# Second attention's table and weight loads issued during the first attention, with the residual input awaited at its use

A Trainium2 kernel in raw Bass, reviewed for correctness before it was run.

## The reference

~~~python
import numpy as np
import jax
import jax.numpy as jnp
def _softmax(x, axis=-1):
    return jax.nn.softmax(x, axis=axis)
def _gelu(x):
    return jax.nn.gelu(x, approximate=True)
def _silu(x):
    return jax.nn.silu(x)
def _sigmoid(x):
    return jax.nn.sigmoid(x)
def _layernorm(x, axis=-1, eps=1e-05):
    m = jnp.mean(x, axis=axis, keepdims=True)
    v = jnp.var(x, axis=axis, keepdims=True)
    return (x - m) / jnp.sqrt(v + eps)
def _scatter_add(tgt, idx, src, axis=0):
    return tgt.at[idx].add(src)
def _segment_sum(src, seg, n):
    return jax.ops.segment_sum(src, seg, n)
kernel_name = 'mk_adaln_attn_ffn_d1_seqx_r4_4112a3'
def setup_inputs(seed: int=0):
    np.random.seed(seed)
    _w = jnp.asarray
    def _rec_inputs():
        import jax
        import jax.numpy as jnp
        _rk = jax.random.key(seed)
        x = 7.22e-05 + 1 * jax.random.normal(jax.random.fold_in(_rk, 1), (8, 256, 512), jnp.float32)
        _lenS = 256 - jax.random.randint(jax.random.fold_in(_rk, 7), (8,), 0, max(1, 256 // 4) + 1, jnp.int32)
        _lenS2 = 256 - jax.random.randint(jax.random.fold_in(_rk, 8), (8,), 0, max(1, 256 // 4) + 1, jnp.int32)
        cond_2048 = jax.random.bernoulli(jax.random.fold_in(_rk, 11), 0.8975, (8, 512)).astype(jnp.float32)
        return (x, cond_2048)
    x, cond_2048 = _rec_inputs()
    def _L0_cond_setup():
        import jax, jax.numpy as jnp
        import numpy as np
        import math
        D_MODEL = 256
        NUM_HEAD = 16
        NEG_INF = -1e+30
        key = jax.random.key(seed)
        k_x, k_m, k_q, k_k, k_v = jax.random.split(key, 5)
        B, C, T = (4, D_MODEL, 512)
        x = jax.random.normal(k_x, (B, C, T), dtype=jnp.float32)
        mask = (jax.random.uniform(k_m, (B, T)) < 0.9).astype(jnp.float32)
        limit = math.sqrt(6.0 / (C + C))
        Wq = jax.random.uniform(k_q, (C, C), minval=-limit, maxval=limit, dtype=jnp.float32)
        Wk = jax.random.uniform(k_k, (C, C), minval=-limit, maxval=limit, dtype=jnp.float32)
        Wv = jax.random.uniform(k_v, (C, C), minval=-limit, maxval=limit, dtype=jnp.float32)
        b = jnp.zeros((1,), dtype=jnp.float32)
        return {'x': x, 'mask': mask, 'Wq': Wq, 'Wk': Wk, 'Wv': Wv, 'b': b}
    _L0_cond_all = _L0_cond_setup()
    _L0_cond_in = {k: v for k, v in _L0_cond_all.items() if k in ('Wq', 'Wk', 'Wv', 'b')}
    del _L0_cond_all
    def _L0_attn_setup():
        import jax, jax.numpy as jnp
        import numpy as np
        import math
        NUM_HEADS = 16
        HEAVY_RATIO = 0.1
        RECENT_RATIO = 0.1
        ROPE_THETA = 10000.0
        def _rotate_half(x):
            d = x.shape[-1]
            return jnp.concatenate([-x[..., d // 2:], x[..., :d // 2]], axis=-1)
        def _rope(q, k, seq_len, head_dim, dtype):
            inv_freq = 1.0 / ROPE_THETA ** (jnp.arange(0, head_dim, 2, dtype=jnp.float32) / head_dim)
            pos = jnp.arange(seq_len, dtype=jnp.float32)
            freqs = pos[:, None] * inv_freq[None, :]
            emb = jnp.concatenate([freqs, freqs], axis=-1)
            cos = jnp.cos(emb).astype(dtype)[None, None]
            sin = jnp.sin(emb).astype(dtype)[None, None]
            q = q * cos + _rotate_half(q) * sin
            k = k * cos + _rotate_half(k) * sin
            return (q, k)
        key = jax.random.key(seed)
        ks = jax.random.split(key, 5)
        b, s, h = (1, 512, 512)
        return {'hidden_states': jax.random.normal(ks[0], (b, s, h), dtype=jnp.float32), 'Wq': jax.random.normal(ks[1], (h, h), dtype=jnp.float32) * 0.02, 'Wk': jax.random.normal(ks[2], (h, h), dtype=jnp.float32) * 0.02, 'Wv': jax.random.normal(ks[3], (h, h), dtype=jnp.float32) * 0.02, 'Wo': jax.random.normal(ks[4], (h, h), dtype=jnp.float32) * 0.02}
    _L0_attn_all = _L0_attn_setup()
    _L0_attn_in = {k: v for k, v in _L0_attn_all.items() if k in ('Wq', 'Wk', 'Wv', 'Wo')}
    del _L0_attn_all
    def _L0_cond2_setup():
        import jax, jax.numpy as jnp
        import numpy as np
        B, T, D = (16, 128, 512)
        key = jax.random.key(seed)
        k0, k1, k2, k3 = jax.random.split(key, 4)
        scale = 1.0 / np.sqrt(D)
        return {'initial_state': jax.random.normal(k0, (B, D), jnp.float32), 'inputs': jax.random.normal(k1, (B, T, D), jnp.float32), 'W_ih': jax.random.normal(k2, (D, 3 * D), jnp.float32) * scale, 'W_hh': jax.random.normal(k3, (D, 3 * D), jnp.float32) * scale, 'b_ih': jnp.zeros((3 * D,), jnp.float32), 'b_hh': jnp.zeros((3 * D,), jnp.float32)}
    _L0_cond2_all = _L0_cond2_setup()
    _L0_cond2_in = {k: v for k, v in _L0_cond2_all.items() if k in ('W_ih', 'W_hh', 'b_ih', 'b_hh')}
    del _L0_cond2_all
    def _L0_ffn_setup():
        import jax, jax.numpy as jnp
        import numpy as np
        E, TOP_K, D, H = (8, 2, 512, 352)
        B, S = (2, 512)
        key = jax.random.key(seed)
        ks = jax.random.split(key, 8)
        x = jax.random.normal(ks[0], (B, S, D), dtype=jnp.float32)
        gate_w = jax.random.normal(ks[1], (E, D), dtype=jnp.float32) * (1.0 / np.sqrt(D))
        gate_b = jax.random.normal(ks[2], (E,), dtype=jnp.float32) * 0.01
        bias = jnp.zeros((E,), dtype=jnp.float32)
        w1 = jax.random.normal(ks[3], (E, H, D), dtype=jnp.float32) * (1.0 / np.sqrt(D))
        b1 = jax.random.normal(ks[4], (E, H), dtype=jnp.float32) * 0.01
        w2 = jax.random.normal(ks[5], (E, D, H), dtype=jnp.float32) * (1.0 / np.sqrt(H))
        b2 = jax.random.normal(ks[6], (E, D), dtype=jnp.float32) * 0.01
        return {'x': x, 'gate_w': gate_w, 'gate_b': gate_b, 'bias': bias, 'w1': w1, 'b1': b1, 'w2': w2, 'b2': b2}
    _L0_ffn_all = _L0_ffn_setup()
    _L0_ffn_in = {k: v for k, v in _L0_ffn_all.items() if k in ('gate_w', 'gate_b', 'bias', 'w1', 'b1', 'w2', 'b2')}
    del _L0_ffn_all
    return {'x': x, 'cond_2048': cond_2048, 'L0_cond_Wq': _L0_cond_in['Wq'], 'L0_cond_Wk': _L0_cond_in['Wk'], 'L0_cond_Wv': _L0_cond_in['Wv'], 'L0_cond_b': _L0_cond_in['b'], 'L0_attn_Wq': _L0_attn_in['Wq'], 'L0_attn_Wk': _L0_attn_in['Wk'], 'L0_attn_Wv': _L0_attn_in['Wv'], 'L0_attn_Wo': _L0_attn_in['Wo'], 'L0_cond2_W_ih': _L0_cond2_in['W_ih'], 'L0_cond2_W_hh': _L0_cond2_in['W_hh'], 'L0_cond2_b_ih': _L0_cond2_in['b_ih'], 'L0_cond2_b_hh': _L0_cond2_in['b_hh'], 'L0_ffn_gate_w': _L0_ffn_in['gate_w'], 'L0_ffn_gate_b': _L0_ffn_in['gate_b'], 'L0_ffn_bias': _L0_ffn_in['bias'], 'L0_ffn_w1': _L0_ffn_in['w1'], 'L0_ffn_b1': _L0_ffn_in['b1'], 'L0_ffn_w2': _L0_ffn_in['w2'], 'L0_ffn_b2': _L0_ffn_in['b2']}
def reference(x, cond_2048, L0_cond_Wq, L0_cond_Wk, L0_cond_Wv, L0_cond_b, L0_attn_Wq, L0_attn_Wk, L0_attn_Wv, L0_attn_Wo, L0_cond2_W_ih, L0_cond2_W_hh, L0_cond2_b_ih, L0_cond2_b_hh, L0_ffn_gate_w, L0_ffn_gate_b, L0_ffn_bias, L0_ffn_w1, L0_ffn_b1, L0_ffn_w2, L0_ffn_b2):
    import jax
    import jax.numpy as jnp
    def _L0_cond_ref(x, mask, Wq, Wk, Wv, b):
        import jax, jax.numpy as jnp
        import numpy as np
        import math
        D_MODEL = 256
        NUM_HEAD = 16
        NEG_INF = -1e+30
        B, C, T = x.shape
        H = NUM_HEAD
        Dh = C // H
        def proj(W):
            y = jnp.einsum('oc,bct->bto', W, x)
            return y.reshape(B, T, H, Dh).transpose(0, 2, 1, 3)
        Q, K, V = (proj(Wq), proj(Wk), proj(Wv))
        att = jnp.einsum('bhqd,bhkd->bhqk', Q, K) * (1.0 / math.sqrt(Dh))
        att = att + b[0]
        m = mask[:, None, None, :]
        att = att * m + (1.0 - m) * NEG_INF
        att = jax.nn.softmax(att, axis=-1)
        y = jnp.einsum('bhqk,bhkd->bhqd', att, V)
        y = y.transpose(0, 2, 1, 3).reshape(B, T, C)
        return y.transpose(0, 2, 1)
    def _L0_attn_ref(hidden_states, Wq, Wk, Wv, Wo):
        import jax, jax.numpy as jnp
        import numpy as np
        import math
        NUM_HEADS = 16
        HEAVY_RATIO = 0.1
        RECENT_RATIO = 0.1
        ROPE_THETA = 10000.0
        def _rotate_half(x):
            d = x.shape[-1]
            return jnp.concatenate([-x[..., d // 2:], x[..., :d // 2]], axis=-1)
        def _rope(q, k, seq_len, head_dim, dtype):
            inv_freq = 1.0 / ROPE_THETA ** (jnp.arange(0, head_dim, 2, dtype=jnp.float32) / head_dim)
            pos = jnp.arange(seq_len, dtype=jnp.float32)
            freqs = pos[:, None] * inv_freq[None, :]
            emb = jnp.concatenate([freqs, freqs], axis=-1)
            cos = jnp.cos(emb).astype(dtype)[None, None]
            sin = jnp.sin(emb).astype(dtype)[None, None]
            q = q * cos + _rotate_half(q) * sin
            k = k * cos + _rotate_half(k) * sin
            return (q, k)
        b, s, hidden = hidden_states.shape
        H = NUM_HEADS
        d = hidden // H
        def proj(W):
            return (hidden_states @ W.T).reshape(b, s, H, d).transpose(0, 2, 1, 3)
        q, k, v = (proj(Wq), proj(Wk), proj(Wv))
        q, k = _rope(q, k, s, d, hidden_states.dtype)
        scores = jnp.einsum('bhqd,bhkd->bhqk', q, k) / math.sqrt(d)
        neg = jnp.finfo(scores.dtype).min
        i = jnp.arange(s)[:, None]
        j = jnp.arange(s)[None, :]
        causal = jnp.where(j <= i, jnp.array(0.0, scores.dtype), neg)
        scores = jnp.maximum(scores + causal, neg)
        heavy_budget = int(HEAVY_RATIO * s)
        recent_budget = int(RECENT_RATIO * s)
        tmp_attn = jax.nn.softmax(scores.astype(jnp.float32), axis=-1).astype(scores.dtype)
        tmp_sum = jnp.sum(tmp_attn, axis=-2)
        _, topk_idx = jax.lax.top_k(tmp_sum, heavy_budget)
        heavy_mask = jnp.any(topk_idx[..., :, None] == jnp.arange(s)[None, None, None, :], axis=-2)
        band = jnp.abs(i - j) <= recent_budget
        mask = heavy_mask[:, :, None, :] | band[None, None]
        scores = jnp.where(mask, scores, neg)
        probs = jax.nn.softmax(scores.astype(jnp.float32), axis=-1).astype(q.dtype)
        attn = jnp.einsum('bhqk,bhkd->bhqd', probs, v)
        attn = attn.transpose(0, 2, 1, 3).reshape(b, s, hidden)
        return attn @ Wo.T
    def _L0_cond2_ref(initial_state, inputs, W_ih, W_hh, b_ih, b_hh):
        import jax, jax.numpy as jnp
        import numpy as np
        B, T, D = (16, 128, 512)
        def cell(h, x):
            gi = x @ W_ih + b_ih
            gh = h @ W_hh + b_hh
            i_r, i_z, i_n = jnp.split(gi, 3, axis=-1)
            h_r, h_z, h_n = jnp.split(gh, 3, axis=-1)
            r = jax.nn.sigmoid(i_r + h_r)
            z = jax.nn.sigmoid(i_z + h_z)
            n = jnp.tanh(i_n + r * h_n)
            h_new = (1.0 - z) * n + z * h
            return (h_new, h_new)
        xs = jnp.swapaxes(inputs, 0, 1)
        _, hs = jax.lax.scan(cell, initial_state, xs)
        return jnp.swapaxes(hs, 0, 1)
    def _L0_ffn_ref(x, gate_w, gate_b, bias, w1, b1, w2, b2):
        import jax, jax.numpy as jnp
        import numpy as np
        E, TOP_K, D, H = (8, 2, 512, 352)
        B, S = (2, 512)
        b, s, d = x.shape
        xf = x.reshape(-1, d)
        scores = xf @ gate_w.T + gate_b + bias
        top_scores, top_idx = jax.lax.top_k(scores, TOP_K)
        gates = jax.nn.softmax(top_scores, axis=-1)
        comb = jnp.sum(jax.nn.one_hot(top_idx, E, dtype=gates.dtype) * gates[..., None], axis=1)
        h = jax.nn.silu(jnp.einsum('td,ehd->teh', xf, w1) + b1)
        y = jnp.einsum('teh,edh->ted', h, w2) + b2
        out = jnp.einsum('ted,te->td', y, comb)
        return out.reshape(b, s, d)
    x = x + _L0_attn_ref(_L0_cond_ref(x, cond_2048, L0_cond_Wq, L0_cond_Wk, L0_cond_Wv, L0_cond_b), L0_attn_Wq, L0_attn_Wk, L0_attn_Wv, L0_attn_Wo)
    x = x + _L0_ffn_ref(_L0_cond2_ref(cond_2048, x, L0_cond2_W_ih, L0_cond2_W_hh, L0_cond2_b_ih, L0_cond2_b_hh), L0_ffn_gate_w, L0_ffn_gate_b, L0_ffn_bias, L0_ffn_w1, L0_ffn_b1, L0_ffn_w2, L0_ffn_b2)
    return x
_drawn_inputs = setup_inputs
def setup_inputs(seed=0):
    import zlib
    import numpy as np
    out = dict(_drawn_inputs(seed))
    spreads = {'L0_cond2_b_ih': (0.0, 0.39), 'L0_cond2_b_hh': (0.0, 0.384), 'L0_ffn_bias': (0.0, 0.1)}
    factors = {'cond_2048': 4.037,
     'L0_cond_Wq': 6.267,
     'L0_cond_Wk': 5.752,
     'L0_cond_Wv': 6.202,
     'L0_attn_Wq': 8.0,
     'L0_attn_Wk': 8.0,
     'L0_attn_Wv': 5.785,
     'L0_attn_Wo': 6.358,
     'L0_ffn_gate_b': 12.611,
     'L0_ffn_b1': 38.665,
     'L0_ffn_b2': 22.497}
    for name, (base, spread) in spreads.items():
        noise = np.random.default_rng([zlib.crc32(name.encode()), seed]).standard_normal(out[name].shape)
        drawn = base * np.exp(spread * noise) if base else spread * noise
        out[name] = jnp.asarray(drawn.astype(out[name].dtype))
    for name, factor in factors.items():
        out[name] = (out[name] * factor).astype(out[name].dtype)
    return out
~~~

## The kernel before

This version passed the check below.

Parts that the change does not touch are left out, as marked.

~~~python
from contextlib import ExitStack
import concourse.bass as bass
from concourse import mybir
F32 = mybir.dt.float32
F16 = mybir.dt.float16
BF16 = mybir.dt.bfloat16
I32 = mybir.dt.int32
ALU = mybir.AluOpType
ACT = mybir.ActivationFunctionType
AX = mybir.AxisListType
P = 128
B, S, D = 8, 256, 512
KD = D // P
KS = S // P
NH = 16
DH1 = S // NH
DH2 = D // NH
HPC = P // DH2
NEG = -1e30
HEAVY = int(0.1 * S)
RECENT = int(0.1 * S)
G3 = 3 * D
NQ = G3 // P
NE, HF = 8, 352
TOK = B * S
FC = (HF + P - 1) // P
HL = HF - (FC - 1) * P
SPT = 32
TT = SPT * B
NT = S // SPT
HFP = FC * P
EH = NE // 2
C_ID = 0
C_DESC8 = C_ID + P
C_ALL = C_DESC8 + NE
C_ROT = 0
C_CAUS = C_ROT + P
C_NB0 = C_CAUS + P
C_NB1 = C_NB0 + P
C_COSQ = C_NB1 + P
C_SINQ = C_COSQ + S
C_COSK = C_SINQ + S
C_SINK = C_COSK + S
C_HEAD = C_SINK + S
C_DESC = C_HEAD + HPC
T_ALL = C_DESC + S
def program(nc, ins, out):
    ctx = ExitStack()
    with ctx:
        def sb(stack, name, shape, dt=F32):
            return stack.enter_context(nc.sbuf_tensor(name, shape, dt))
        def sem(stack, name):
            return stack.enter_context(nc.semaphore(name))
        ps = ctx.enter_context(nc.psum_tensor("ps", [P, 8, 512], F32))
        cst = sb(ctx, "cst", [P, C_ALL])
        x1T = sb(ctx, "x1T", [P, KD, S, B])
        ident = cst[:, C_ID:C_ID + P]
        att = ExitStack()
        with att:
            hT = sb(att, "hT", [P, KD, B, S])
            first_attention_uniform_and_general(nc, ins, ps, cst, ident, x1T, hT, sb, sem)
            second_attention(nc, ins, ps, cst, ident, x1T, hT, sb, sem)
        gru_and_ffn(nc, ins, out, ps, cst, ident, x1T, sb, sem)
def first_attention_uniform_and_general(nc, ins, ps, cst, ident, x1T, hT, sb, sem):
    st = ExitStack()
    with st:
        xall = sb(st, "xall", [P, KS, B, D])
        wv = sb(st, "wv", [P, KS, S])
        mask = sb(st, "mask", [B, D])
        b0 = sb(st, "b0", [B, 1])
        pen = sb(st, "pen", [B, D])
        top = sb(st, "top", [B, 1])
        zf = sb(st, "zf", [B, 1])
        wm = sb(st, "wm", [B, D])
        cnt = sb(st, "cnt", [B, 1])
        rcnt = sb(st, "rcnt", [B, 1])
        bz = sb(st, "bz", [B, 1])
        bias = sb(st, "bias", [B, D])
        ksc = sb(st, "ksc", [B, D])
        xw = sb(st, "xw", [P, KS, B])
        junk = sb(st, "junk", [P, D])
        ones = sb(st, "ones", [P, P])
        xwb = sb(st, "xwb", [P, KS, B, P])
        flag = sb(st, "flag", [1, 1], I32)
        scr_bias = nc.dram_tensor("scr_bias", [B, D], F32).ap()
        scr_ksc = nc.dram_tensor("scr_ksc", [B, D], F32).ap()
        d_mask = sem(st, "d_mask")
        d_cst = sem(st, "d_cst")
        d_x = sem(st, "d_x")
        d_xT = sem(st, "d_xT")
        d_wv = sem(st, "d_wv")
        d_scr = sem(st, "d_scr")
        v_step = sem(st, "v_step")
        v_ones = sem(st, "v_ones")
        v_w = sem(st, "v_w")
        v_rows = sem(st, "v_rows")
        p_w = sem(st, "p_w")
        v_xw = sem(st, "v_xw")
        v_xwb = sem(st, "v_xwb")
        p_y = sem(st, "p_y")
        a_hT = sem(st, "a_hT")
        p_flag = sem(st, "p_flag")
        with nc.Block() as block:
            @block.sync
            def _(sp):
                sp.dma_start(mask[:, :], ins["cond"]).then_inc(d_mask, 16)
                sp.dma_start(b0[:, :], ins["cond_b"]).then_inc(d_mask, 16)
                sp.dma_start(cst[:, :], ins["consts"]).then_inc(d_cst, 16)
                for k in range(KS):
                    for b in range(0, B, 4):
                        sp.dma_start(xall[:, k, b:b + 4, :],
                                     ins["x"][b:b + 4, k * P:(k + 1) * P, :].rearrange("b p t -> p b t"))\
                            .then_inc(d_x, 16)
                sp.dma_start(wv[:, :, :], ins["cond_WvT"].rearrange("(k p) o -> p k o", p=P)).then_inc(d_wv, 16)
                sp.dma_start(x1T[:, :, :, :].rearrange("p k s b -> p k (s b)"),
                             ins["xT"].rearrange("(k p) n -> p k n", p=P)).then_inc(d_xT, 16)
                sp.wait_ge(v_rows, 2)
                sp.dma_start(scr_bias, bias[:, :]).then_inc(d_scr, 16)
                sp.dma_start(scr_ksc, ksc[:, :]).then_inc(d_scr, 16)
                sp.wait_ge(d_scr, 32)
                sp.wait_ge(d_xT, 16)
            @block.vector
            def _(dve):
                n = [0]
                def step(ins_):
                    n[0] += 1
                    ins_.then_inc(v_step, 1)
                    dve.wait_ge(v_step, n[0])
                nc.vector.memset(ones[:, :], 1.0).then_inc(v_ones, 1)
                dve.wait_ge(d_mask, 32)
                step(nc.vector.tensor_scalar(pen[:, :], mask[:, :], -1.0, 1.0, ALU.mult, ALU.add))
                step(nc.vector.tensor_scalar(pen[:, :], pen[:, :], NEG, None, ALU.mult))
                step(nc.vector.tensor_reduce(top[:, :], pen[:, :], AX.X, ALU.max))
                step(nc.vector.tensor_scalar(wm[:, :], pen[:, :], top[:, 0:1], None, ALU.is_equal))
                step(nc.vector.tensor_reduce(cnt[:, :], wm[:, :], AX.X, ALU.add))
                step(nc.vector.reciprocal(rcnt[:, :], cnt[:, :]))
                nc.vector.tensor_scalar(wm[:, :], wm[:, :], rcnt[:, 0:1], None, ALU.mult).then_inc(v_w, 1)
                step(nc.vector.tensor_scalar(zf[:, :], top[:, :], 0.0, None, ALU.is_equal))
                step(nc.vector.tensor_tensor(bz[:, :], b0[:, :], zf[:, :], ALU.mult))
                step(nc.vector.tensor_scalar(pen[:, :], pen[:, :], top[:, 0:1], None, ALU.subtract))
                nc.vector.scalar_tensor_tensor(out=bias[:, :], in0=mask[:, :], scalar=bz[:, 0:1],
                                               in1=pen[:, :], op0=ALU.mult, op1=ALU.add).then_inc(v_rows, 1)
                nc.vector.tensor_scalar(ksc[:, :], mask[:, :], zf[:, 0:1], DH1 ** -0.5, ALU.mult, ALU.mult)\
                    .then_inc(v_rows, 1)
                dve.wait_ge(d_x, 16 * 2 * KS)
                for b in range(B):
                    dve.wait_ge(p_w, b + 1)
                    for k in range(KS):
                        step(nc.vector.tensor_tensor_reduce(junk[:, :], xall[:, k, b, :], ps[:, b, :], 1.0, 0.0,
                                                            ALU.mult, ALU.add, xw[:, k, b:b + 1]))
                for b in range(B):
# ... lines 152 to 156 left out
                dve.wait_ge(v_step, n[0] + 1)
            @block.tensor
            def _(pe):
                pe.wait_ge(v_w, 1)
                pe.wait_ge(d_cst, 16)
                for b in range(B):
                    nc.tensor.matmul(ps[:, b, :], ident[0:B, b:b + 1].broadcast_to((B, P)), wm[:, :],
                                     start=True, stop=True).then_inc(p_w, 1)
                pe.wait_ge(d_wv, 16)
                pe.wait_ge(v_xwb, B * KS)
                for b in range(B):
# ... lines 168 to 170 left out
                    for k in range(KS):
                        last = nc.tensor.matmul(ps[:, bank, 0:S], xwb[:, k, b, :], wv[:, k, :],
                                                start=(k == 0), stop=(k == KS - 1))
                    last.then_inc(p_y, 1)
                nc.tensor.matmul(ps[0:1, 7, 0:1], zf[:, :], ones[0:B, 0:1], start=True, stop=True)\
                    .then_inc(p_flag, 1)
            @block.scalar
            def _(act):
                for b in range(B):
                    act.wait_ge(p_y, b + 1)
                    for t in range(KD):
                        nc.scalar.activation(hT[:, t, b, :], ps[:, b % 4, 0:S], ACT.Copy).then_inc(a_hT, 1)
                act.wait_ge(a_hT, B * KD)
        general = ExitStack()
        with general:
# ... lines 186 to 209 left out
            g_done = sem(general, "g_done")
            with nc.Block() as block:
                @block.sync
                def _(sp):
                    go = sp.value_load(flag[0:1, 0:1], min_val=0, max_val=B)
                    with sp.If(go > 0):
                        with sp.Fori(0, B) as b:
                            with sp.Fori(0, NH) as h:
# ... lines 218 to 223 left out
                                sp.dma_start(gks[:, :], scr_ksc[bass.ds(b, 1), :].broadcast_to((DH1, D)))\
                                    .then_inc(g_in, 16)
                @block.tensor
                def _(pe):
                    go = pe.value_load(flag[0:1, 0:1], min_val=0, max_val=B)
                    with pe.If(go > 0):
                        with pe.Fori(0, B) as b:
                            with pe.Fori(0, NH) as h:
# ... lines 232 to 241 left out
                                for t in range(KD):
                                    last = nc.tensor.matmul(ps[:, 3, t * DH1:(t + 1) * DH1],
                                                            vh[:, t * P:(t + 1) * P], ident[0:DH1, 0:DH1],
                                                            start=True, stop=True)
                                last.then_inc(g_vt, 1)
                                for q in range(KD):
# ... lines 248 to 254 left out
                                    for t in range(KD):
                                        last = nc.tensor.transpose(ps[:, 5, t * P:(t + 1) * P],
                                                                   e[:, t * P:(t + 1) * P], ident)
                                    last.then_inc(g_t, 1)
                                    pe.wait_ge(g_ts, nq + 1)
# ... lines 260 to 264 left out
                                pe.wait_ge(g_done, (n + 1) * KD + 1)
                @block.vector
                def _(dve):
                    go = dve.value_load(flag[0:1, 0:1], min_val=0, max_val=B)
                    with dve.If(go > 0):
                        dve.nop().then_inc(g_done, 1)
                        with dve.Fori(0, B) as b:
                            with dve.Fori(0, NH) as h:
# ... lines 273 to 279 left out
                                nc.vector.tensor_copy(vT[:, :, :].rearrange("p t d -> p (t d)"),
                                                      ps[:, 3, 0:KD * DH1]).then_inc(g_vs, 1)
                                for q in range(KD):
                                    nq = n * KD + q
                                    dve.wait_ge(g_s, nq + 1)
                                    nc.vector.tensor_reduce(nmax[:, q:q + 1], ps[:, 4, :], AX.X, ALU.max,
                                                            negate=True).then_inc(g_m, 1)
                                    dve.wait_ge(g_t, nq + 1)
                                    nc.vector.tensor_copy(eT[:, :, :].rearrange("p t d -> p (t d)"), ps[:, 5, :])\
                                        .then_inc(g_ts, 1)
                                    dve.wait_ge(g_e, nq + 2)
                                    nc.vector.reciprocal(rl[:, q:q + 1], lsum[:, q:q + 1]).then_inc(g_r, 1)
                                    dve.wait_ge(g_r, nq + 1)
                                    dve.wait_ge(g_o, nq + 1)
                                    nc.vector.tensor_scalar(
                                        hT[:, q, bass.ds(b, 1), bass.ds(h * DH1, DH1)].rearrange("p a d -> p (a d)"),
                                        ps[:, 6, 0:DH1], rl[:, q:q + 1], None, ALU.mult).then_inc(g_done, 1)
                @block.scalar
                def _(act):
                    go = act.value_load(flag[0:1, 0:1], min_val=0, max_val=B)
                    with act.If(go > 0):
                        act.nop().then_inc(g_e, 1)
                        with act.Fori(0, B) as b:
                            with act.Fori(0, NH) as h:
                                n = b * NH + h
                                for q in range(KD):
                                    nq = n * KD + q
                                    act.wait_ge(g_m, nq + 1)
                                    nc.scalar.activation(e[:, :], ps[:, 4, :], ACT.Exp, bias=nmax[:, q:q + 1],
                                                         accum_out=lsum[:, q:q + 1]).then_inc(g_e, 1)
def second_attention(nc, ins, ps, cst, ident, x1T, hT, sb, sem):
    st = ExitStack()
    with st:
        tab = sb(st, "tab", [P, T_ALL])
        wq = sb(st, "wq", [P, KD, D])
        wk = sb(st, "wk", [P, KD, D])
        wv = sb(st, "wv2", [P, KD, D])
        wo = sb(st, "wo", [P, KD, D])
        masks = sb(st, "masks", [P, 4, P], BF16)
        hb = sb(st, "hb", [P, KD, S])
        raw = sb(st, "raw", [P, 2, KD, S])
        rot = sb(st, "rot", [P, 2, KD, S])
        kz = sb(st, "kz", [P, HPC, KD, S])
        v = sb(st, "v", [P, KS, D])
        tmp = sb(st, "tmp", [P, KD, S])
        E = sb(st, "E", [P, NEX, P + S])
        En = sb(st, "En", [P, NEN, P + S])
        ET = sb(st, "ET", [P, HPC, P + S])
        nm = sb(st, "nm", [P, 2, NH, 2])
        ls = sb(st, "ls", [P, 2, NH, 2])
        rl = sb(st, "rl", [P, 2, NH, 2])
        rdiag = sb(st, "rdiag", [P, NH, 2, CG])
        tsum = sb(st, "tsum", [P, S])
        work = sb(st, "work", [P, S])
        top8 = sb(st, "top8", [P, 8])
        code = sb(st, "code", [P, S])
        cmax = sb(st, "cmax", [P, 1])
        light = sb(st, "light", [P, S])
        lcol = sb(st, "lcol", [P, KS, P])
        dg = sb(st, "dg", [P, NDG, KS, P], BF16)
        oT = sb(st, "oT", [P, KD, S])
        d_w = sem(st, "e_w")
        d_tab = sem(st, "e_tab")
        v_init = sem(st, "e_init")
        c_hb = sem(st, "c_hb")
        p_qk = sem(st, "p_qk")
        a_raw = sem(st, "a_raw")
        p_rot = sem(st, "p_rot")
        v_rot = sem(st, "v_rot")
        a_kz = sem(st, "a_kz")
        v_kz = sem(st, "v_kz")
        p_v = sem(st, "p_v")
        a_v = sem(st, "a_v")
        p_s = sem(st, "p_s")
        v_m = sem(st, "v_m")
        a_e = sem(st, "a_e")
        v_r = sem(st, "v_r")
        v_d = sem(st, "v_d")
        p_c = sem(st, "p_c")
        v_k = sem(st, "v_k")
        p_l = sem(st, "p_l")
        v_l = sem(st, "v_l")
        g_d = sem(st, "g_d")
        v_n = sem(st, "v_n")
        p_t = sem(st, "p_t")
        a_t = sem(st, "a_t")
        p_av = sem(st, "p_av")
        a_o = sem(st, "a_o")
        p_o = sem(st, "p_o")
        v_x = sem(st, "v_x")
        with nc.Block() as block:
            @block.sync
            def _(sp):
                sp.dma_start(tab[:, :], ins["table"]).then_inc(d_tab, 16)
                for t, name in ((wq, "attn_WqT"), (wk, "attn_WkT"), (wv, "attn_WvT"), (wo, "attn_WoT")):
                    sp.dma_start(t[:, :, :], ins[name].rearrange("(k p) o -> p k o", p=P)).then_inc(d_w, 16)
            @block.gpsimd
            def _(pool):
                def diagonals(b):
                    pool.wait_ge(v_l, b + 1)
                    for h in range(NH):
                        if h >= NDG:
                            pool.wait_ge(p_s, b * 2 * NH + NH + h - NDG + 2)
                        nc.gpsimd.tensor_tensor(dg[:, h % NDG, :, :],
                                                masks[:, 0, :].unsqueeze(1).broadcast_to((P, KS, P)),
                                                lcol[:, :, row_of(h):row_of(h) + 1].broadcast_to((P, KS, P)), ALU.mult)\
                            .then_inc(g_d, 1)
                with pool.Fori(0, B) as b:
                    pool.wait_ge(p_v, b + 1)
                    nc.gpsimd.tensor_copy(hb[:, :, :], hT[:, :, bass.ds(b, 1), :].rearrange("p k a s -> p k (a s)"))\
                        .then_inc(c_hb, 1)
                    diagonals(b)
            @block.tensor
            def _(pe):
                pe.nop().then_inc(p_v, 1)
                pe.nop().then_inc(p_s, 1)
                pe.wait_ge(d_w, 64)
                pe.wait_ge(d_tab, 16)
                pe.wait_ge(v_init, 3)
                def scores(b, r, h, more=False):
                    n = b * (2 * NH) + r * NH + h
                    bank = h % 4
                    m, q = h // HPC, h % HPC
                    if r == 0 and h < 4:
                        if h == 0:
                            pe.wait_ge(v_x, b * KD + 1)
# ... lines 406 to 428 left out
                def project(b):
                    for i, w in enumerate((wq, wk)):
                        for m in range(KD):
                            for k in range(KD):
                                last = nc.tensor.matmul(ps[:, 2 * i + m // 2, (m % 2) * S:(m % 2 + 1) * S],
                                                        w[:, k, m * P:(m + 1) * P],
                                                        hT[:, k, bass.ds(b, 1), :].rearrange("p a s -> p (a s)"),
                                                        start=(k == 0 and m % 2 == 0), stop=(k == KD - 1),
                                                        skip_group_check=True)
                        last.then_inc(p_qk, 1)
                def swap(b, i):
                    pe.wait_ge(a_raw, b * 2 + i + 1)
                    for m in range(KD):
                        last = nc.tensor.matmul(ps[:, 4 + 2 * i + m // 2, (m % 2) * S:(m % 2 + 1) * S],
                                                tab[:, C_ROT:C_ROT + P], raw[:, i, m, :],
                                                start=(m % 2 == 0), stop=True, skip_group_check=True)
                    last.then_inc(p_rot, 1)
                def batch(b, more):
                    for h in range(NH + AHEAD_SUMS):
                        if h < NH:
                            scores(b, 0, h)
                        if h == NH:
                            pe.wait_ge(c_hb, b + 1)
                            for c in range(KS):
                                for k in range(KD):
                                    last = nc.tensor.matmul(ps[:, 6 + c, :], hb[:, k, c * P:(c + 1) * P], wv[:, k, :],
                                                            start=(k == 0), stop=(k == KD - 1))
                            last.then_inc(p_v, 1)
# ... lines 457 to 472 left out
                    for c in range(KS):
                        last = nc.tensor.matmul(ps[:, 5, c * P:(c + 1) * P], light[:, c * P:(c + 1) * P],
                                                ident, start=True, stop=True)
                    last.then_inc(p_l, 1)
                    for h in range(NH + AHEAD + 1):
# ... lines 478 to 480 left out
                        if 0 <= g < NH:
# ... lines 482 to 489 left out
                            for c in range(3):
                                last = nc.tensor.transpose(ps[:, bank, c * P:(c + 1) * P],
                                                           En[:, g % NEN, c * P:(c + 1) * P], ident)
                            last.then_inc(p_t, 1)
                        g = h - AHEAD - 1
# ... lines 495 to 516 left out
                    for m in range(KD):
                        for k in range(KD):
                            last = nc.tensor.matmul(ps[:, m, 0:S], wo[:, k, m * P:(m + 1) * P], oT[:, k, :],
                                                    start=(k == 0), stop=(k == KD - 1))
                        last.then_inc(p_o, 1)
# ... lines 522 to 526 left out
                batch(B - 1, False)
            @block.scalar
            def _(act):
                def exps(b, r, h):
# ... lines 531 to 547 left out
                act.nop().then_inc(a_kz, 1)
                act.wait_ge(d_tab, 16)
                def copy_raw(b):
                    for i in range(2):
# ... lines 552 to 555 left out
                def batch(b, more):
                    act.wait_ge(v_rot, b * 6 + 6)
                    for q in range(2):
                        nc.scalar.activation(kz[:, q, :, :].rearrange("p m s -> p (m s)"),
                                             rot[:, 1, :, :].rearrange("p m s -> p (m s)"), ACT.Copy,
                                             scale=tab[:, C_HEAD + q:C_HEAD + q + 1]).then_inc(a_kz, 1)
                    for h in range(NH):
                        exps(b, 0, h)
# ... lines 564 to 588 left out
                batch(B - 1, False)
            @block.vector
            def _(dve):
                dve.wait_ge(d_tab, 16)
                nc.vector.tensor_copy(masks[:, 0, :], ident)
                for i, c in enumerate((C_CAUS, C_NB0, C_NB1)):
                    last = nc.vector.tensor_copy(masks[:, i + 1, :], tab[:, c:c + P])
                last.then_inc(v_init, 1)
                nc.vector.memset(rdiag[:, :, :, :], 0.0).then_inc(v_init, 1)
# ... lines 598 to 613 left out
                def rotate(b):
                    for i, (c, s) in enumerate(((C_COSQ, C_SINQ), (C_COSK, C_SINK))):
                        dve.wait_ge(p_rot, b * 2 + i + 1)
                        if i == 0:
                            dve.wait_ge(p_s, b * 2 * NH + 1)
                            dve.wait_ge(a_kz, b * 2 + 1)
                        cos = tab[:, c:c + S].unsqueeze(1).broadcast_to((P, KD, S))
                        sin = tab[:, s:s + S].unsqueeze(1).broadcast_to((P, KD, S))
                        nc.vector.tensor_tensor(tmp[:, :, :],
                                                ps[:, 4 + 2 * i:6 + 2 * i, :].rearrange("p a (m s) -> p (a m) s", s=S),
# ... lines 624 to 629 left out
                    for q in range(2, HPC):
                        nc.vector.tensor_scalar(kz[:, q, :, :], rot[:, 1, :, :], tab[:, C_HEAD + q:C_HEAD + q + 1],
                                                None, ALU.mult).then_inc(v_kz, 1)
                def batch(b, more):
# ... lines 634 to 650 left out
                        step(nc.vector.match_replace(work[:, :], top8[:, :], src[:, :], -1.0))
                        src = work
                    for _ in range(HEAVY % 8):
                        step(nc.vector.max(top8[:, :], work[:, :]))
                        step(nc.vector.scalar_tensor_tensor(out=code[:, :], in0=work[:, :], scalar=top8[:, 0:1],
                                                            in1=tab[:, C_DESC:C_DESC + S],
                                                            op0=ALU.is_equal, op1=ALU.mult))
                        step(nc.vector.tensor_reduce(cmax[:, :], code[:, :], AX.X, ALU.max))
                        step(nc.vector.tensor_scalar(code[:, :], code[:, :], cmax[:, 0:1], -1e6,
                                                     ALU.is_equal, ALU.mult))
                        step(nc.vector.tensor_tensor(work[:, :], work[:, :], code[:, :], ALU.add))
                    step(nc.vector.tensor_scalar(light[:, :], work[:, :], 0.0, None, ALU.is_ge))
                    assert c[0] == K_STEPS
                    dve.wait_ge(p_l, b + 1)
                    nc.vector.tensor_copy(lcol[:, :, :].rearrange("p c h -> p (c h)"), ps[:, 5, 0:KS * P])\
                        .then_inc(v_l, 1)
                    for h in range(NH + 1):
                        if h < NH:
                            maxima(b, 1, h)
                        if h >= 1:
                            g = h - 1
                            recip(b, 1, g)
                            if g >= NEN:
                                dve.wait_ge(p_t, b * NH + g - NEN + 1)
                            nc.vector.tensor_scalar(En[:, g % NEN, 0:P], E[:, g % NEX, 0:P], rl[:, 1, g, 0:1], None,
                                                    ALU.mult).then_inc(v_n, 1)
                            nc.vector.tensor_scalar(En[:, g % NEN, P:P + S], E[:, g % NEX, P:P + S], rl[:, 1, g, 1:2],
                                                    None, ALU.mult).then_inc(v_n, 1)
                    if more:
                        rotate(b + 1)
                    for m in range(KD):
                        dve.wait_ge(p_o, b * KD + m + 1)
                        xv = x1T[:, m, :, bass.ds(b, 1)].rearrange("p s a -> p (s a)")
                        nc.vector.tensor_tensor(xv, ps[:, m, 0:S], xv, ALU.add).then_inc(v_x, 1)
                rotate(0)
                with dve.Fori(0, B - 1) as b:
                    batch(b, True)
                batch(B - 1, False)
AHEAD_SUMS, AHEAD = 3, 3
NEX = 8
NEN = 3
CGS = 4
CG = P // CGS
def row_of(h):
    return (h % CGS) * CG + h // CGS
NDG = 3
K_STEPS = 2 + 2 * (HEAVY // 8) + 5 * (HEAVY % 8)
NCH = NE * FC
DOWN_FIRST, DOWN_LAST = 10, 38
DOWN_AT = [DOWN_FIRST + n * (DOWN_LAST - DOWN_FIRST + 1) // (2 * NCH) for n in range(2 * NCH)]
def room_for_ups():
    load = [sum(x % SPT == s for x in DOWN_AT) for s in range(SPT)]
    at, s = [], 1
    for _ in range(2 * NCH):
        while load[s] >= 3 + (s % MORE == 1) or at[-2:] == [s, s]:
            s += 1
        at.append(s)
        load[s] += 1
    return at
MORE = 4
UP_AT = room_for_ups()
ACT_AT = [x + 1 for x in UP_AT[1::2]]
GATE_AT = [max(ACT_AT[i] + 1, 6 + 2 * (i // FC) + i % FC // 2) for i in range(NCH)]
CAST_AT = [x + 1 for x in GATE_AT]
REST_AT = [x + 2 for x in GATE_AT]
BCAST_AT = [GATE_AT[e * FC] - 2 for e in range(NE)]
CB_AT = [x + 1 for x in BCAST_AT]
B2_AT = [9, 10, 9, 9]
Y_AT = [39, 39, 40, 40]
TB = 8
RING = 8
# ... lines 722 to 734 left out
LAST_STEPS = Y_AT[-1] - SPT + 1
# ... lines 736 to 740 left out
WIDE = 2
R_STEPS = 17
def gru_and_ffn(nc, ins, out, ps, cst, ident, x1T, sb, sem):
    top = ExitStack()
    with top:
# ... lines 746 to 759 left out
        gi_d = nc.dram_tensor("gi_d", [P, NQ, S, B], F32).ap()
        prepare(nc, ins, ps, cst, ident, x1T, whf, w1f, w2f, gi_d, h32, hp, gwp, b1, b1s, b2, gb, bhp, ones2, sc, sb, sem)
        recurrence_and_ffn(nc, ins, out, ps, cst, ident, x1T, whf, w1f, w2f, gi, gi_d, h32, hp, gwp, b1, b1s, b2, gb,
                           bhp, ones2, sc, sb, sem)
BEFORE = 4
O_WHH, O_H, O_W1, O_W2, O_GW, O_B1 = range(6)
S_H, S_WHH, S_W1, S_W2, S_GW, S_UNG, S_UN1, S_UN1I, S_CB, S_UN2, S_UN2I, S_UNR, S_U, S_T = range(6, 20)
N_SC = 20
def prepare(nc, ins, ps, cst, ident, x1T, whf, w1f, w2f, gi_d, h32, hp, gwp, b1, b1s, b2, gb, bhp, ones2, sc, sb, sem):
    st = ExitStack()
    with st:
# ... lines 771 to 784 left out
        d_s = sem(st, "q_small")
        d_w = sem(st, "q_big")
        d_g = [sem(st, f"q_gi{j}") for j in range(4)]
        v_z = sem(st, "q_zero")
# ... lines 789 to 792 left out
        a_i = sem(st, "q_ai")
        with nc.Block() as block:
            @block.sync
            def _(sp):
                sp.dma_start(bgi[:, 0, :], ins["b_ih"]).then_inc(d_b, 16)
# ... lines 798 to 814 left out
                for j in range(4):
                    sp.wait_ge(d_g[j], 16 * NT * NQ // 4 + 16)
            @block.tensor
            def _(pe):
                def tiles(t0, t1):
                    with pe.Fori(t0, t1) as t:
                        for q in range(NQ):
# ... lines 822 to 825 left out
                            for k in range(KD):
                                last = nc.tensor.matmul(
                                    ps[:, q % 4, 0:TT], wi[:, k, q * P:(q + 1) * P],
                                    x1T[:, k, bass.ds(t * SPT, SPT), :].rearrange("p s b -> p (s b)"),
                                    start=(k == 0), stop=(k == KD - 1))
                            last.then_inc(p_i, 1)
# ... lines 832 to 834 left out
                for i in range(6):
                    last = nc.tensor.transpose(ps[0:1, 6 + i // 3, (i % 3) * P:(i % 3 + 1) * P], mxa[:, i:i + 1], ident)
                last.then_inc(p_a, 1)
                pe.wait_ge(v_a, 11)
                nc.tensor.matmul(ps[:, 6, 0:6], ones1[:, :], mx1[:, :], start=True, stop=True).then_inc(p_a, 1)
                tiles(BEFORE, NT)
            @block.scalar
            def _(act):
                act.wait_ge(v_b, 1)
                act.nop().then_inc(a_i, 1)
                with act.Fori(0, NT) as t:
                    for q in range(NQ):
                        act.wait_ge(d_g[q % 4], t * (16 * NQ // 4) + 16 * (q // 4) + 16)
                        act.wait_ge(p_i, t * NQ + q + 1)
                        nc.scalar.activation(stage[:, q % 4, :], ps[:, q % 4, 0:TT], ACT.Identity,
                                             bias=bsum[:, q:q + 1]).then_inc(a_i, 1)
            @block.gpsimd
            def _(pool):
                for j in range(4):
# ... lines 854 to 866 left out
                for j, (to, source) in enumerate(pieces):
                    pool.wait_ge(a_i, 5 * j // 2 + 2)
                    pool.dma_start(to, source).then_inc(d_w, 16)
            @block.vector
            def _(dve):
                n = [0]
# ... lines 873 to 891 left out
                step(big(mx[:, O_B1, 0:1], b1[:, :, :]))
                dve.wait_ge(d_w, 16 * (2 * KD + FC))
                for k in range(KD):
                    big(mx[:, O_WHH, k:k + 1], whf[:, k, :])
# ... lines 896 to 956 left out
                step(nc.vector.tensor_tensor(bh32[:, :], bh32[:, :], bhi, ALU.subtract))
                step(nc.vector.tensor_scalar(bh32[:, :], bh32[:, :], ident[0:2, 1:2], None, ALU.mult))
                step(nc.vector.scalar_tensor_tensor(out=bhp[:, :], in0=bhi, scalar=ident[0:2, 0:1],
                                                    in1=bh32[:, :], op0=ALU.mult, op1=ALU.add))
                step(nc.vector.tensor_scalar(h32[:, :, :], h32[:, :, :], sc[:, S_H:S_H + 1], None, ALU.mult))
# ... lines 962 to 967 left out
                step(nc.vector.tensor_scalar(b2[:, :], b2[:, :], sc[0:NE, S_UN2I:S_UN2I + 1], None, ALU.mult))
def recurrence_and_ffn(nc, ins, out, ps, cst, ident, x1T, whf, w1f, w2f, gi, gi_d, h32, hp, gwp, b1, b1s, b2, gb,
                       bhp, ones2, sc, sb, sem):
    whp = whf[:, :, :].bitcast(F16).rearrange("p k (w q n) -> p k w q n", w=2, q=3)
# ... lines 972 to 974 left out
    with st:
# ... lines 976 to 1032 left out
        def start(eng, *sems):
            for s in sems:
                eng.nop().then_inc(s, 1)
        with nc.Block() as block:
            @block.sync
            def _(sp):
                def load(t, half):
# ... lines 1040 to 1043 left out
                def store(f):
                    ready(sp, v_y, (f + 1) * KD)
                    sp.dma_start(out[:, bass.ds(f * TT, TT)].rearrange("(k p) n -> p k n", p=P),
                                 x1T[:, :, bass.ds(f * SPT, SPT), :].rearrange("p k s b -> p k (s b)"))\
                        .then_inc(d_o, 16)
                def next_loads(t):
# ... lines 1050 to 1061 left out
                sp.wait_ge(d_o, 16 * NT)
            @block.tensor
            def _(pe):
                def up(f, i, half):
# ... lines 1066 to 1095 left out
                def ffn_slice(f, s, now, late):
# ... lines 1097 to 1109 left out
                    if s == 3 and now:
                        ready(pe, v_rt, (f + 1) * R_STEPS)
                        for g in range(2):
                            last = nc.tensor.transpose(ps[0:NE, 3, g * P:(g + 1) * P], comb[:, g, :], ident)
                        last.then_inc(p_ct, 1)
                    for m, g in due(B2_AT, s, f, now, late):
                        second_biases(g, m)
                    for e, g in due(BCAST_AT, s, f, now, late):
                        if e == 0:
                            ready(pe, v_ct, g + 1)
                        ready(pe, a_cb, g * NE + e)
                        nc.tensor.matmul(ps[:, 3, 0:TT], ident[0:NE, e:e + 1].broadcast_to((NE, P)),
                                         combT[:, :], start=True, stop=True).then_inc(p_bc, 1)
                    for i, g in due(DOWN_AT, s, f, now, late):
# ... lines 1124 to 1157 left out
                tile(NT + 1, False, False, True, LAST_STEPS)
            @block.scalar
            def _(act):
                def step(n):
# ... lines 1162 to 1211 left out
                tile(NT + 1, False, False, True, LAST_STEPS)
            @block.gpsimd
            def _(pool):
                def tile(t, now, late, steps=SPT):
# ... lines 1216 to 1376 left out
def kernel(x, cond_2048, L0_cond_Wq, L0_cond_Wk, L0_cond_Wv, L0_cond_b, L0_attn_Wq, L0_attn_Wk, L0_attn_Wv,
# ... lines 1378 to 1414 left out
    ins = {k: nc.dram_tensor(f"in_{k}", v.shape, mybir.dt.from_np(v.dtype), kind="ExternalInput").ap()
           for k, v in arrays.items()}
    out = nc.dram_tensor("out_0", (D, S * B), F32, kind="ExternalOutput").ap()
# ... lines 1418 to 1422 left out
~~~

## The change

The second attention needs a 7 KiB-per-partition table and four projection weights, which were loaded only after the first attention had ended. The change gives these buffers and their semaphores the lifetime of both attentions and queues the loads on the sync engine behind the first attention's own inputs. They then land while the first attention computes. The residual input `x1T` is no longer awaited at the end of the first block; the vector engine waits for it just before it adds the attention output.

~~~diff
--- before.py
+++ after.py
@@ -57,12 +57,18 @@
         ident = cst[:, C_ID:C_ID + P]
         att = ExitStack()
         with att:
             hT = sb(att, "hT", [P, KD, B, S])
-            first_attention_uniform_and_general(nc, ins, ps, cst, ident, x1T, hT, sb, sem)
-            second_attention(nc, ins, ps, cst, ident, x1T, hT, sb, sem)
+            tab = sb(att, "tab", [P, T_ALL])
+            weights = [sb(att, name, [P, KD, D]) for name in ("wq", "wk", "wv2", "wo")]
+            d_w = sem(att, "e_w")
+            d_tab = sem(att, "e_tab")
+            d_xT = sem(att, "d_xT")
+            first_attention_uniform_and_general(nc, ins, ps, cst, ident, x1T, hT, tab, weights, d_w, d_tab, d_xT,
+                                                sb, sem)
+            second_attention(nc, ps, cst, ident, x1T, hT, tab, weights, d_w, d_tab, d_xT, sb, sem)
         gru_and_ffn(nc, ins, out, ps, cst, ident, x1T, sb, sem)
-def first_attention_uniform_and_general(nc, ins, ps, cst, ident, x1T, hT, sb, sem):
+def first_attention_uniform_and_general(nc, ins, ps, cst, ident, x1T, hT, tab, weights, d_w, d_tab, d_xT, sb, sem):
     st = ExitStack()
     with st:
         xall = sb(st, "xall", [P, KS, B, D])
         wv = sb(st, "wv", [P, KS, S])
@@ -86,9 +92,8 @@
         scr_ksc = nc.dram_tensor("scr_ksc", [B, D], F32).ap()
         d_mask = sem(st, "d_mask")
         d_cst = sem(st, "d_cst")
         d_x = sem(st, "d_x")
-        d_xT = sem(st, "d_xT")
         d_wv = sem(st, "d_wv")
         d_scr = sem(st, "d_scr")
         v_step = sem(st, "v_step")
         v_ones = sem(st, "v_ones")
@@ -111,15 +116,17 @@
                         sp.dma_start(xall[:, k, b:b + 4, :],
                                      ins["x"][b:b + 4, k * P:(k + 1) * P, :].rearrange("b p t -> p b t"))\
                             .then_inc(d_x, 16)
                 sp.dma_start(wv[:, :, :], ins["cond_WvT"].rearrange("(k p) o -> p k o", p=P)).then_inc(d_wv, 16)
+                sp.dma_start(tab[:, :], ins["table"]).then_inc(d_tab, 16)
+                for t, name in zip(weights, ("attn_WqT", "attn_WkT", "attn_WvT", "attn_WoT")):
+                    sp.dma_start(t[:, :, :], ins[name].rearrange("(k p) o -> p k o", p=P)).then_inc(d_w, 16)
                 sp.dma_start(x1T[:, :, :, :].rearrange("p k s b -> p k (s b)"),
                              ins["xT"].rearrange("(k p) n -> p k n", p=P)).then_inc(d_xT, 16)
                 sp.wait_ge(v_rows, 2)
                 sp.dma_start(scr_bias, bias[:, :]).then_inc(d_scr, 16)
                 sp.dma_start(scr_ksc, ksc[:, :]).then_inc(d_scr, 16)
                 sp.wait_ge(d_scr, 32)
-                sp.wait_ge(d_xT, 16)
             @block.vector
             def _(dve):
                 n = [0]
                 def step(ins_):
@@ -306,16 +313,12 @@
                                     nq = n * KD + q
                                     act.wait_ge(g_m, nq + 1)
                                     nc.scalar.activation(e[:, :], ps[:, 4, :], ACT.Exp, bias=nmax[:, q:q + 1],
                                                          accum_out=lsum[:, q:q + 1]).then_inc(g_e, 1)
-def second_attention(nc, ins, ps, cst, ident, x1T, hT, sb, sem):
+def second_attention(nc, ps, cst, ident, x1T, hT, tab, weights, d_w, d_tab, d_xT, sb, sem):
     st = ExitStack()
     with st:
-        tab = sb(st, "tab", [P, T_ALL])
-        wq = sb(st, "wq", [P, KD, D])
-        wk = sb(st, "wk", [P, KD, D])
-        wv = sb(st, "wv2", [P, KD, D])
-        wo = sb(st, "wo", [P, KD, D])
+        wq, wk, wv, wo = weights
         masks = sb(st, "masks", [P, 4, P], BF16)
         hb = sb(st, "hb", [P, KD, S])
         raw = sb(st, "raw", [P, 2, KD, S])
         rot = sb(st, "rot", [P, 2, KD, S])
@@ -337,10 +340,8 @@
         light = sb(st, "light", [P, S])
         lcol = sb(st, "lcol", [P, KS, P])
         dg = sb(st, "dg", [P, NDG, KS, P], BF16)
         oT = sb(st, "oT", [P, KD, S])
-        d_w = sem(st, "e_w")
-        d_tab = sem(st, "e_tab")
         v_init = sem(st, "e_init")
         c_hb = sem(st, "c_hb")
         p_qk = sem(st, "p_qk")
         a_raw = sem(st, "a_raw")
@@ -367,13 +368,8 @@
         a_o = sem(st, "a_o")
         p_o = sem(st, "p_o")
         v_x = sem(st, "v_x")
         with nc.Block() as block:
-            @block.sync
-            def _(sp):
-                sp.dma_start(tab[:, :], ins["table"]).then_inc(d_tab, 16)
-                for t, name in ((wq, "attn_WqT"), (wk, "attn_WkT"), (wv, "attn_WvT"), (wo, "attn_WoT")):
-                    sp.dma_start(t[:, :, :], ins[name].rearrange("(k p) o -> p k o", p=P)).then_inc(d_w, 16)
             @block.gpsimd
             def _(pool):
                 def diagonals(b):
                     pool.wait_ge(v_l, b + 1)
@@ -677,8 +673,9 @@
                             nc.vector.tensor_scalar(En[:, g % NEN, P:P + S], E[:, g % NEX, P:P + S], rl[:, 1, g, 1:2],
                                                     None, ALU.mult).then_inc(v_n, 1)
                     if more:
                         rotate(b + 1)
+                    dve.wait_ge(d_xT, 16)
                     for m in range(KD):
                         dve.wait_ge(p_o, b * KD + m + 1)
                         xv = x1T[:, m, :, bass.ds(b, 1)].rearrange("p s a -> p (s a)")
                         nc.vector.tensor_tensor(xv, ps[:, m, 0:S], xv, ALU.add).then_inc(v_x, 1)
~~~

## The check

The check is the build for the chip, then a run in the instruction-level simulator with its race detector on. The run must end, and the outputs must be finite and agree with the reference within bounds. The ways it can end:

A. it passes
B. a data race: two accesses to the same memory (SBUF, PSUM or DRAM) that nothing orders, a PSUM bank conflict among them
C. a semaphore race: a wait that different increments can meet, or an increment or clear that is not ordered with a wait and can change what the wait sees
D. deadlock or hang: instructions wait on each other for ever, whether the build finds the cycle, the simulator stops, or the run times out
E. NaN or inf turns up in an output or on the way
F. wrong values: finite, but they differ from the reference by more than the check allows
G. a read of memory that was never written or still holds another tile's data, or an access out of bounds
H. the build refuses the kernel: no space, an operand or instruction that the hardware rules do not allow, or a check of the builder such as low-precision accumulation
I. the chip stops the program with an error

## The review, before the run

The change moves buffers, DMAs and one wait. No arithmetic changes, so the risks are ordering, lifetime, space and names.

**`x1T` (least trusted).** The old `sp.wait_ge(d_xT, 16)` put the load ahead of the block's end for every engine. Now only the vector engine waits: `dve.wait_ge(d_xT, 16)`, directly before the loop that reads and writes `xv`.
- No visible line of either attention touches `x1T` earlier. The first attention computes from `xall`, and the second projects from `hT` and `hb`.
- `batch` runs 7 times in the `Fori` and once after it. The wait is a constant 16 on a semaphore that one DMA raises once, so later trips pass at once.
- The next visible reader is the tensor engine in `prepare`, after the second block. The vector engine has then passed the wait and rewritten every column, so the order holds through the block's end.

**`tab`.** One DMA gives 16. Tensor, scalar and vector each keep their own `wait_ge(d_tab, 16)`. Gpsimd reads only `hT`, `masks` and `lcol`, and `diagonals` first waits on `v_l`, which the vector engine raises after building `masks`.

**Weights.** Four DMAs give 64 on `d_w`, and `pe.wait_ge(d_w, 64)` asks for the whole sum, so no partial count can satisfy it. Only matmuls read the weights. The list order `wq, wk, wv2, wo` matches both the `zip` with the input names and `wq, wk, wv, wo = weights`.

**Other loads of the first block.** The removed wait hid no other need:
- `d_mask` reaches 32 and `d_x` reaches 64, both awaited by vector.
- `d_cst` and `d_wv` are awaited by tensor.
- `d_scr` reaches 32 and is awaited by sync before the general block reads the scratch rows.

**DMAs in flight across blocks.** Their semaphores live in `att`, and so do their destinations, but for `x1T`, which is on the outer stack, so leaving the first attention's stack frees none of them. All three semaphores are fully awaited before `att` closes and `prepare` may reuse the space.

**A block without sync code.** The second block now has no sync function. The first block already runs without gpsimd code, so an absent engine is accepted. Sync must still not run ahead into `prepare`, whose DMAs overwrite freed SBUF. This relies on the block's end holding all engines, which the kernel's other handoffs suggest.

**SBUF, bytes per partition in the first attention:**
- `cst`, `x1T` and `hT` take 66,080.
- `tab` takes 1796 × 4 = 7,184, and the four weights 32,768.
- `xall` takes 32,768, `wv` 2,048 and the five `[B, D]` rows 10,240.
- `junk`, `ones` and `xwb` take 10,752, and the rest is small.

The sum is about 162,000 before the general path's buffers. Those are hidden, but the visible shapes are rows of 512 floats, 2 KiB each, so roughly 20 KB. The second attention already takes about 190,800, and its total is unchanged. The Trainium skill's page "SBUF — State Buffer" gives about 208 KiB usable, so the new peak fits.

**Names and scope.** `ins` leaves `second_attention`, and the only visible uses were in the deleted sync function. The names "wq", "wk" and "tab" are now live beside the general path's hidden buffers. The existing "wv2" suffix suggests names were already kept distinct across the program. Only two more semaphores, `e_w` and `e_tab`, are live over the general block.

**Deadlock.** The new loads are issued unconditionally, before `sp.wait_ge(v_rows, 2)`, and wait on nothing. The scratch stores now queue behind more data, which costs time only.

**PSUM and numerics.** No bank, accumulation flag or dtype changes.

What remains is the hidden lines: an early use of `x1T`, a leftover `ins`, or a name clash.

Chances: A 87%, B 4%, C 2%, D 1.5%, E 0.5%, F 1%, G 1%, H 2.5%, I 0.5%.

Forecast: A

## The result

The version passed the check.

## Which parts matter

Each of these was run through the same check:

- the change without its part at lines 115 to 121 (from `sp.dma_start(x1T[:, :, :, :].rearrange("p k s b -> p k (s b)"),`) of the kernel before: deadlocked ("DeadlockException: Deadlock detected! / simulate(): machine quiescent with 14 timeline(s) still parked — deadlock: /   core 0 I-1893: parked on SemWait { wait: SyncWait { sync_type: semaphore, id: 101, ant_name: Some("e_tab"), wait_mode: sem_ge_imm, wait_value: Some(16), wait_reg: None }, receive_overhead_ns: 4 }")

## Why

**The loads and their waits.** The first attention's sync function now issues `sp.dma_start(tab[:, :], ins["table"]).then_inc(d_tab, 16)` and four weight DMAs. It does so before its first wait, `sp.wait_ge(v_rows, 2)`, so nothing holds them back. In the second attention, tensor, scalar and vector each have a wait on `d_tab` for 16, and tensor also has `pe.wait_ge(d_w, 64)`. Four DMAs of 16 make exactly 64, so no three can satisfy that wait.

The run with this part left out shows that nothing else issues the table's load. That version no longer had the second attention's sync function and did not have the new loads either. The waits come later in the code than the place where the loads should stand, and no increment of `e_tab` existed anywhere. The simulator stopped with a wait on "e_tab" for 16. This is a missing increment, not a cycle of engines waiting on each other. The message shows one of the 14 parked timelines and does not name its engine. Tensor meets `pe.wait_ge(d_w, 64)` before its own `d_tab` wait.

**Buffers still being filled when the first attention ends.** The loads into `tab`, the weights and `x1T` may still be in flight at that point. `tab` and the weights are allocated on `att`, and `x1T` on the outer stack. Closing the first attention's `st` therefore frees none of their space, and the second attention's new buffers cannot land on them. Had they been allocated on `st`, later buffers could have been given bytes that a DMA was still writing (not run). All three semaphores are awaited in full before `att` closes.

**`x1T`.** The old `sp.wait_ge(d_xT, 16)` before the block's end covered every engine. Its replacement is `dve.wait_ge(d_xT, 16)`, just before the loop that reads and rewrites `xv`. One DMA raises the semaphore once and nothing shown lowers it, so the seven trips of the `Fori` and the batch after it all pass on the same 16.

The weight waits could not have stood in for it. The Trainium skill's page "DMA: Bandwidth & Descriptors" says that DMAs from one issuing engine do not complete first in, first out. Without the new wait, the first addition would have had nothing shown ordering it after the load (not run). After the second attention, tensor reads `x1T` in `prepare`. If a block's end holds every engine, as the kernel's handoffs rely on, vector has by then passed the wait and rewritten every column.

**Space.** The visible buffers of the first attention now take about 162,000 bytes per partition. The second attention's total stays near 190,800. The build accepted both, the general path's hidden buffers included.

**What the evidence does not settle.** The run with a part left out removed the new loads and kept the old `d_xT` wait, all at once. It shows that the loads are needed. It does not show that `dve.wait_ge(d_xT, 16)` is needed, nor that the `att` lifetime is. For those, the argument is the code as read, plus a pass with the race detector on. How much time the change saves is not shown either.

## On a chip

Whether the earlier loads save time on a chip is open, because no timing is shown. The ordering should carry over: for each moved load, every engine shown reading it in the second attention waits for the full sum of its DMAs, and the Trainium skill's page "DMA: Bandwidth & Descriptors" names the full completion count as the point at which the data has landed. Nothing shown was run on a chip.

## The review in hindsight

The forecast was right. The deciding step was to treat the removed `sp.wait_ge(d_xT, 16)` as the riskiest line. The review asked what else that wait had protected, found the first visible use of `x1T` at the vector addition, and found the new wait directly before it.

It also closed the lifetime question by placing semaphores and destinations in `att` (`x1T` is on the outer stack), and the count question with "no partial count can satisfy it". Its remark that the new loads "wait on nothing" excludes a hang at the issuing end. The run without those loads, which parked on `e_tab`, shows that the second attention's waits depend on them.

Its remaining doubts, an early use of `x1T`, a leftover `ins` and a name clash, lay in lines not printed. The pass shows that none of them stopped the build or the run.

## What to carry to other kernels

When a DMA is moved to an earlier block, check that something still issues it on every path: the run without the moved loads hung on their semaphore. Check next that the destination stays allocated until the load has landed and its last use is over, and that each consumer waits for the full sum of increments or is ordered behind an engine that has. When a wait at a block's end is dropped, find the first use of that data on every engine and put a wait on that load's own semaphore there, or check that the engine is ordered behind one that has waited; a wait on an earlier DMA from the same queue does not replace it.
